# A change to a kernel

A Trainium2 kernel in raw Bass. Each change is traced through the code before it is run; then its result is given, and at the end why.

## The inputs

From the reference program:

~~~python
kernel_name = 'mk_seq_preln_d1_jaxref_r8_4b14d4'
_drawn_inputs = setup_inputs
def setup_inputs(seed: int=0):
    np.random.seed(seed)
    _w = jnp.asarray
    def _L0_attn_setup():
        import jax, jax.numpy as jnp
        import numpy as np
        HEADS = 16
        def _fm(t):
            return jax.nn.elu(t) + 1.0
        key = jax.random.key(seed)
        ks = jax.random.split(key, 9)
        B, N, D = (4, 1024, 128)
        s = 1.0 / np.sqrt(D)
        return {'x': jax.random.normal(ks[0], (B, N, D), dtype=jnp.float32), 'wq': jax.random.normal(ks[1], (D, D), dtype=jnp.float32) * s, 'bq': jnp.zeros((D,), dtype=jnp.float32), 'wk': jax.random.normal(ks[2], (D, D), dtype=jnp.float32) * s, 'bk': jnp.zeros((D,), dtype=jnp.float32), 'wv': jax.random.normal(ks[3], (D, D), dtype=jnp.float32) * s, 'bv': jnp.zeros((D,), dtype=jnp.float32), 'wo': jax.random.normal(ks[4], (D, D), dtype=jnp.float32) * s, 'bo': jnp.zeros((D,), dtype=jnp.float32)}
    _L0_attn_in = _L0_attn_setup()
    def _L0_ffn_setup():
        import jax, jax.numpy as jnp
        import numpy as np
        B, S, D, E, F = (2, 256, 128, 8, 512)
        key = jax.random.key(seed)
        ks = jax.random.split(key, 4)
        return {'hidden_states': jax.random.normal(ks[0], (B, S, D), dtype=jnp.float32), 'Wr': jax.random.normal(ks[1], (D, E), dtype=jnp.float32) * (1.0 / np.sqrt(D)), 'W1': jax.random.normal(ks[2], (E, D, F), dtype=jnp.float32) * (1.0 / np.sqrt(D)), 'b1': jnp.zeros((E, F), dtype=jnp.float32), 'W2': jax.random.normal(ks[3], (E, F, D), dtype=jnp.float32) * (1.0 / np.sqrt(F)), 'b2': jnp.zeros((E, D), dtype=jnp.float32)}
    _L0_ffn_in = _L0_ffn_setup()
    _d = {'L0_attn_x': _L0_attn_in['x'], 'L0_attn_wq': _L0_attn_in['wq'], 'L0_attn_bq': _L0_attn_in['bq'], 'L0_attn_wk': _L0_attn_in['wk'], 'L0_attn_bk': _L0_attn_in['bk'], 'L0_attn_wv': _L0_attn_in['wv'], 'L0_attn_bv': _L0_attn_in['bv'], 'L0_attn_wo': _L0_attn_in['wo'], 'L0_attn_bo': _L0_attn_in['bo'], 'L0_ffn_Wr': _L0_ffn_in['Wr'], 'L0_ffn_W1': _L0_ffn_in['W1'], 'L0_ffn_b1': _L0_ffn_in['b1'], 'L0_ffn_W2': _L0_ffn_in['W2'], 'L0_ffn_b2': _L0_ffn_in['b2']}
    _x0 = _d['L0_attn_x']
    _d['L0_attn_x'] = jax.random.normal(jax.random.fold_in(jax.random.key(seed), 1), (4, 512, 128), dtype=_x0.dtype)
    del _x0
    return _d
def setup_inputs(seed=0):
    import zlib
    import numpy as np
    out = dict(_drawn_inputs(seed))
    spreads = {'L0_attn_bq': (0.0, 2.0),
     'L0_attn_bk': (0.0, 2.0),
     'L0_attn_bv': (0.0, 0.1),
     'L0_attn_bo': (0.0, 0.1),
     'L0_ffn_b1': (0.0, 0.314),
     'L0_ffn_b2': (0.0, 0.1)}
    factors = {}
    for name, (base, spread) in spreads.items():
        noise = np.random.default_rng([zlib.crc32(name.encode()), seed]).standard_normal(out[name].shape)
        drawn = base * np.exp(spread * noise) if base else spread * noise
        out[name] = jnp.asarray(drawn.astype(out[name].dtype))
    for name, factor in factors.items():
        out[name] = (out[name] * factor).astype(out[name].dtype)
    return out
~~~

## The kernel

This version passes the check below. Parts that the changes do not touch are left out, as marked.

~~~python
from contextlib import ExitStack
import concourse.bass as bass
from concourse import mybir
F32 = mybir.dt.float32
F16 = mybir.dt.float16
BF16 = mybir.dt.bfloat16
I32 = mybir.dt.int32
U32 = mybir.dt.uint32
ALU = mybir.AluOpType
ACT = mybir.ActivationFunctionType
AX_X = mybir.AxisListType.X
P = 128
HEADS = 16
LN_EPS = 1e-5
DEN_EPS = 1e-6
WARM_START = (8, 3)
WARM_LAST = (2, 9, 2, 12)
def preln_linear_attention_moe(nc, x, wcat, bias, W1, b1, W2, b2, out):
    B, N, D = x.shape
    E, _, F = W1.shape
    assert D == P and N % P == 0 and F % P == 0
    J = N // P
    T = B * J
    TOK = B * N
    HD = D // HEADS
    FC = F // P
    SLOT_TILES = T + E - 1
    AHEAD = (2, J)
    BEHIND = (2, J)
    def sure(blocks):
        return -(-(blocks * P - E * (P - 1)) // P)
    EARLY = sure((B - 1) * J)
    LATE = SLOT_TILES - EARLY
    RING = 4
    W1_RING = EARLY
    HB_ACT = 3
    GROUP = 4
    H_RING = 4
    SHIFTED, SCALE, PROB, NUMBER = D, D + 1, D + 2, D + 3
    ROW = D + 4
    REGION = TOK
    REGION_SHIFT = 11
    DE = D + E
    ND = D + HEADS
    VW = E + ND
    CNT = J * E
    SKIP = 2 * TOK
    WQ, WK, WR, WV, WO, WOR, BO = 0, D, 2 * D, 2 * D + E, 3 * D + E, 4 * D + E, 4 * D + 2 * E
    QUAD = 32
    BANK = 512
    NEAREST = 1.5 * 2 ** 23
    LV = max(len(AHEAD), len(BEHIND))
    SEG = LV * E - 1
    assert REGION == 1 << REGION_SHIFT and REGION >= TOK and E & (E - 1) == 0
    with ExitStack() as ctx:
        def sb(name, shape, dt=F32):
            return ctx.enter_context(nc.sbuf_tensor(name, shape, dt))
        def sem(name):
            return ctx.enter_context(nc.semaphore(name))
        rows_dram = nc.dram_tensor("routed_rows", [(E + 1) * REGION, ROW], F32, kind="Internal").ap()
        x_sb = sb("x_sb", [P, T, D])
        w_sb = sb("w_sb", [P, BO + 1])
        w1_sb = sb("w1_sb", [P, E, F])
# ... lines 64 to 79 left out
        before = sb("before", [P, P], F16)
# ... lines 81 to 113 left out
        rows = sb("rows", [P, T, ROW])
# ... lines 115 to 118 left out
        first = sb("first", [P, T])
        onehot = sb("onehot", [P, T, E], F16)
        total = sb("total", [P, B, E], F16)
        lms = sb("lms", [P, T, E])
        ex = sb("ex", [P, T, E])
        exsum = sb("exsum", [P, T])
        rk_m = sb("rk_m", [P, T, E])
        rank = sb("rank", [P, T])
        slot_at = sb("slot_at", [P, T], I32)
# ... lines 128 to 158 left out
        w1_st = sb("w1_st", [P, W1_RING, F])
        hid = sb("hid", [P, 2, FC, P])
        psum = ctx.enter_context(nc.psum_tensor("psum", [P, 8 * BANK], F32))
        def bank(i, start=0, size=BANK):
            return psum[:, i * BANK + start:i * BANK + start + size]
# ... lines 164 to 169 left out
        rk_ps = [bank(5 if b < B - 2 else 0, 0, J * E) for b in range(B)]
# ... lines 171 to 184 left out
        ALONE = (0, SLOT_TILES - 1)
# ... lines 186 to 189 left out
        b1_in, b2_in, w1_in, w2_in = sem("b1_in"), sem("b2_in"), sem("w1_in"), sem("w2_in")
# ... lines 191 to 207 left out
        xlg_s, xlg_last = sem("xlg_s"), sem("xlg_last")
        att_mm, x1_s, lg_s = sem("att_mm"), sem("x1_s"), sem("lg_s")
# ... lines 210 to 212 left out
        lms_s, ex_s, exsum_s, prob_s = sem("lms_s"), sem("ex_s"), sem("exsum_s"), sem("prob_s")
        rk_mm, rkm_s, rank_s, slot_at_s, number_s = sem("rk_mm"), sem("rkm_s"), sem("rank_s"), sem("slot_at_s"), sem("number_s")
        parts_of = [(J,)] * (B - 2) + [AHEAD, BEHIND]
        rows_out = [[sem(f"rows_out{b}_{g}") for g in range(len(parts_of[b]))] for b in range(B)]
        pads_out, nm2_s = sem("pads_out"), sem("nm2_s")
        steps_s, early_ch, late_ch, early_expert, early_start, late_expert, late_start = (
            sem("steps_s"), sem("early_ch"), sem("late_ch"), sem("early_expert"), sem("early_start"), sem("late_expert"),
            sem("late_start"))
        slot_in = [sem(f"slot_in{i}") for i in range(SLOT_TILES)]
        y_out = sem("y_out")
        h_s, tT_mm, tT_s, w1_s, w1a_s = sem("h_s"), sem("tT_mm"), sem("tT_s"), sem("w1_s"), sem("w1a_s")
        ha_s = sem("ha_s")
        half_mm, hid_mm, hid_s, y_mm, xb_s, y_s = sem("half_mm"), sem("hid_mm"), sem("hid_s"), sem("y_mm"), sem("xb_s"), sem("y_s")
        block = ctx.enter_context(nc.Block())
        x_v = x.rearrange("b (p j) d -> b p j d", j=J)
        out_flat = out.rearrange("b n d -> (b n) d")
        xs = slice(0, D)
        def part_of(b, j):
            return min(g for g, end in enumerate(parts_of[b]) if end > j)
        def tiles(b):
            return slice(b * J, (b + 1) * J)
        def tile_values(engine, table, top, cols=slice(None)):
            return nc.values_load_multi_w_load_instructions(
                table[0:1, cols], engines=[engine], min_val=0, max_val=top,
                skip_runtime_bounds_check_because="sums of counts of tokens and tiles, which the shapes bound")[1]
        def late_values(engine, i):
            g = i - EARLY
            return tile_values(engine, expert_b, E - 1, slice(g, min(g + GROUP, LATE)))
        def late_group(i):
            return EARLY <= i < SLOT_TILES and (i - EARLY) % GROUP == 0
        @block.sync
        def _(sp):
            sp.dma_start(x_sb[:, 0:J // 2, :], x_v[0][:, 0:J // 2, :]).then_inc(x0_in[0], 16)
            sp.dma_start(bias_in[:], bias).then_inc(bias_in_s, 16)
            for b in range(1, B):
                sp.dma_start(x_sb[:, tiles(b), :], x_v[b]).then_inc(x_in[b], 16)
            sp.dma_start(b1_sb[:], b1).then_inc(b1_in, 16)
            for h in range(2):
                es = slice(h * E // 2, (h + 1) * E // 2)
                sp.dma_start(w1_sb[:, es, :], W1[es].rearrange("e d f -> d e f")).then_inc(w1_in, 16)
            for c in range(FC):
                sp.dma_start(w2_sb[c][:], W2[:, c * P:(c + 1) * P, :].rearrange("e p d -> p e d")).then_inc(w2_in, 16)
            sp.dma_start(b2_sb[:], b2.rearrange("e d -> (e d)").partition_broadcast(P)).then_inc(b2_in, 16)
            sp.wait_ge(number_s, 2)
            sp.dma_start(rows_dram.rearrange("(r n) c -> r n c", n=REGION)[0:E, REGION - P:, :].rearrange("r p c -> p r c"),
                         pad_rows[:].unsqueeze(1).broadcast_to([P, E, ROW])).then_inc(pads_out, 16)
            def rows_there(b, ends, i):
                low = EARLY if b == B - 1 else 0
                for g, end in enumerate(ends):
                    begin = ends[g - 1] if g else 0
                    first_tile = max(low, sure(b * J + begin)) if g else low
                    if i == first_tile:
                        sp.wait_ge(rows_out[b][g], 16 * (end - begin))
            sp.wait_ge(early_start, 1)
            at = tile_values(mybir.EngineType.SP, start_a, (E + 1) * REGION - P)
            sp.wait_ge(pads_out, 16)
            for b in range(B - 2):
                sp.wait_ge(rows_out[b][0], 16 * J)
            for i in range(EARLY):
                rows_there(B - 2, AHEAD, i)
                sp.dma_start(slot[:, i, :], rows_dram[bass.ds(at[i], P), :]).then_inc(slot_in[i], 16)
            sp.wait_ge(late_start, 1)
            ends = [0] + list(range(2, LATE, GROUP)) + [LATE]
            for low, high in zip(ends, ends[1:]):
                at = tile_values(mybir.EngineType.SP, start_b, (E + 1) * REGION - P, slice(low, high))
                for i in range(EARLY + low, EARLY + high):
                    rows_there(B - 1, BEHIND, i)
                    sp.dma_start(slot[:, i, :], rows_dram[bass.ds(at[i - EARLY - low], P), :]).then_inc(slot_in[i], 16)
            sp.wait_ge(y_out, 16 * SLOT_TILES)
        @block.gpsimd
        def _(pool):
            n = [0]
            def cleared(ins):
                n[0] += 1
                ins.then_inc(pool_set, 1)
                pool.wait_ge(pool_set, n[0])
            def select(t, pattern, cm, op, fill, base=0):
                return pool.affine_select(out=t, in_=t, compare_op=op, fill=fill, base=base, pattern=pattern,
                                          channel_multiplier=cm)
# ... lines 292 to 296 left out
            pool.memset(v_sb[:, :, DE:VW], 1.0).then_inc(dve_const, 1)
            pool.memset(rows[:, :, D:ROW], 0.0).then_inc(dve_const, 1)
            pool.memset(pad_rows[:], 0.0).then_inc(dve_const, 1)
            pool.memset(ones16[:], 1.0).then_inc(ones16_s, 1)
            cleared(pool.memset(head_mask[:], 1.0))
            def ln1(b):
                pool.wait_ge(mv1_s, J * (b + 1))
                if b >= 2:
                    pool.tensor_scalar(ve1[:, tiles(b)], mv1[:, tiles(b), 1], LN_EPS, None, ALU.add).then_inc(ve1_s, 1)
                pool.tensor_scalar(nm1[:, tiles(b)], mv1[:, tiles(b), 0], -1.0, None, ALU.mult).then_inc(nm1_s, 1)
                if b == 0:
                    pool.wait_ge(half_s, 1)
                pool.wait_ge(ve1_s, b + 1)
                pool.tensor_tensor(rs1[:, tiles(b)], ve1[:, tiles(b)], minus_half[:], ALU.pow).then_inc(rs1_s, 1)
                pool.wait_ge(nm1_s, b + 1)
                pool.wait_ge(rs1_s, b + 1)
                pool.tensor_tensor(nmr1[:, tiles(b)], nm1[:, tiles(b)], rs1[:, tiles(b)], ALU.mult).then_inc(nmr1_s, 1)
            def x_logits(b):
                pool.wait_ge(v_s, b + 1)
                pool.tensor_tensor(x_lg[:, tiles(b), :], v_sb[:, tiles(b), 0:E],
                                   sd1[:, tiles(b)].unsqueeze(2).broadcast_to([P, J, E]), ALU.mult).then_inc(xlg_s, 1)
            def ln2(b):
                pool.wait_ge(ve2_s, b + 1)
                pool.tensor_tensor(rows[:, tiles(b), SCALE], ve2[:, tiles(b)], minus_half[:], ALU.pow).then_inc(rs2_s, 1)
            def scatter_rows(b, js):
                pool.wait_ge(slot_at_s, b + 1)
                pool.wait_ge(prob_s, b + 1)
                pool.wait_ge(nm2_s, b + 1)
                for j in js:
                    t = b * J + j
                    pool.indirect_dma_start(
                        out=rows_dram, out_offset=bass.IndirectOffsetOnAxis(ap=slot_at[:, t:t + 1].bitcast(U32), axis=0),
                        in_=rows[:, t, :], in_offset=None, bounds_check=(E + 1) * REGION - 1, oob_is_err=False)\
                        .then_inc(rows_out[b][part_of(b, j)], 16)
            def scatter_output(i):
                pool.wait_ge(y_s, i + 1)
                pool.indirect_dma_start(
                    out=out_flat,
                    out_offset=bass.IndirectOffsetOnAxis(ap=slot[:, i, NUMBER:NUMBER + 1].bitcast(U32), axis=0),
                    in_=slot[:, i, xs], in_offset=None, bounds_check=TOK - 1, oob_is_err=False)\
                    .then_inc(y_out, 16)
# ... lines 338 to 346 left out
            ln1(3)
            pool.tensor_tensor(sd1[:], ve1[:], rs1[:], ALU.mult).then_inc(sd1_s, 1)
            pool.wait_ge(sd1_s, 1)
            cleared(pool.memset(before[:], 1.0))
# ... lines 351 to 369 left out
            pool.memset(ones_e[:], 1.0).then_inc(tables_s, 1)
            pool.memset(take_incl[:], 0.0).then_inc(tables_s, 1)
            pool.memset(level_a[:], 0.0).then_inc(tables_s, 1)
            cleared(pool.memset(past_steps[:], float(REGION)))
            for g in range(1, LV):
                pool.memset(past_steps[:, :, g * E - 1:g * E], float(REGION - E * REGION)).then_inc(tables_s, 1)
            pool.wait_ge(number_s, 1)
            x_logits(1)
            ln2(0)
            pool.wait_ge(pads_out, 16)
            scatter_rows(0, range(2))
            x_logits(2)
            ln2(1)
            scatter_rows(0, range(2, J))
            scatter_rows(1, range(2))
            ln2(2)
            scatter_rows(1, range(2, J))
            scatter_rows(2, range(J))
            ln2(3)
# ... lines 389 to 392 left out
        def _(act):
# ... lines 394 to 400 left out
            def normalise(b, js):
                act.wait_ge(x_in[b] if b else x0_in[1], 16)
                act.wait_ge(nmr1_s, b + 1)
                for t in [b * J + j for j in js]:
                    act.activation(xn[:, t, :], x_sb[:, t, :], ACT.Identity, bias=nmr1[:, t:t + 1],
                                   scale=rs1[:, t:t + 1]).then_inc(xn_s, 1)
            def copy_xnT(b):
                act.wait_ge(xnT_mm, b + 1)
                j0 = 0 if b else J // 2
                act.copy(xnT[:, b * J + j0:(b + 1) * J, :],
                         xnT_ps[:, j0 * P:].rearrange("p (j d) -> p j d", d=P)).then_inc(xnT_s, 1)
            def exp_q(b):
                act.wait_ge(q_mm, b + 1)
                act.activation(e_q[:, b % 2, :], q_ps, ACT.Exp, bias=-1.0).then_inc(eq_s, 1)
            def exp_k(b):
                act.wait_ge(k_mm, b + 1)
                act.activation(e_k[:, b % 2 * J:(b % 2 + 1) * J, :], k_ps.rearrange("p (j d) -> p j d", j=J),
                               ACT.Exp, bias=-1.0).then_inc(ek_s, 1)
            def copy_v(b):
                act.wait_ge(v_mm, b + 1)
                act.copy(v_sb[:, tiles(b), 0:DE], v_ps).then_inc(v_s, 1)
            def copy_scT(b):
                act.wait_ge(scT_mm, b + 1)
                act.copy(scT[:, tiles(b), :], scT_ps.rearrange("p (j d) -> p j d", j=J)).then_inc(scT_s, 1)
            def add_eps(b):
                act.wait_ge(nd_mm, b + 1)
                if b == 0:
                    act.wait_ge(eps_s, 1)
                act.activation(den[:, tiles(b), :], nd_ps[:, :, D:ND], ACT.Identity, bias=den_eps[:]).then_inc(den_s, 1)
            def exp_logits(b):
                if b >= 1:
                    act.wait_ge(lms_s, b)
                    act.activation(ex[:, tiles(b), :], lms[:, tiles(b), :], ACT.Exp).then_inc(ex_s, 1)
                    return
                act.wait_ge(lm_s, b + 1)
                act.wait_ge(rs2_s, b + 1)
                for t in range(b * J, (b + 1) * J):
                    act.activation(ex[:, t, :], lm[:, t, :], ACT.Exp, scale=rows[:, t, SCALE:SCALE + 1],
                                   accum_out=exsum[:, t:t + 1]).then_inc(exsum_s, 1)
            normalise(0, range(J // 2, J))
            copy_xnT(0)
# ... lines 442 to 448 left out
            def last_x_logits():
                act.wait_ge(sd1_s, 1)
                act.wait_ge(v_s, B)
                for t in range((B - 1) * J, B * J):
                    act.activation(x_lg[:, t, :], v_sb[:, t, 0:E], ACT.Identity, scale=sd1[:, t:t + 1])\
                        .then_inc(xlg_last, 1)
            def stage_w1(i):
                act.copy(w1_st[:, i, :],
                         w1_sb[:].rearrange("p e f -> p (e f)")[:, bass.ds(expert[i] * F, F)]).then_inc(w1a_s, 1)
            for s in range(1, B - 1):
                normalise(s + 1, range(J))
# ... lines 460 to 467 left out
            add_eps(B - 2)
            exp_q(B - 1)
            exp_logits(B - 3)
            copy_scT(B - 2)
            exp_k(B - 1)
            copy_v(B - 1)
            last_x_logits()
            exp_logits(B - 2)
            add_eps(B - 1)
            copy_scT(B - 1)
            act.wait_ge(early_expert, 1)
            expert = list(tile_values(mybir.EngineType.Activation, expert_a, E - 1))
            act.wait_ge(w1_in, 32)
            for i in range(W1_RING):
                stage_w1(i)
            def normal_rows(i):
                act.wait_ge(slot_in[i], 16)
                act.activation(hb[:, i % H_RING, :], slot[:, i, xs], ACT.Identity, bias=slot[:, i, SHIFTED:SHIFTED + 1],
                               scale=slot[:, i, SCALE:SCALE + 1]).then_inc(ha_s, 1)
            def copy_tT(i):
                act.wait_ge(tT_mm, i + 1)
                act.copy(tT[:, i % RING, :], tT_ps[i % 2][:, 0:P]).then_inc(tT_s, 1)
            def gelu(i):
                for c in range(FC):
                    src = hid2_ps if i in ALONE and c >= FC // 2 else hid_ps[i % 2]
                    if i in ALONE and c == 0:
                        act.wait_ge(half_mm, 1 + ALONE.index(i))
                    elif c == (FC // 2 if i in ALONE else 0):
                        act.wait_ge(hid_mm, i + 1)
                    act.activation(hid[:, i % 2, c, :], src[:, c * P:(c + 1) * P], ACT.Gelu,
                                   bias=b1_sb[:, bass.ds(expert[i] * FC + c, 1)]).then_inc(hid_s, 1)
            act.wait_ge(b1_in, 16)
            normal_rows(0)
            normal_rows(1)
            copy_tT(0)
            exp_logits(B - 1)
            act.preload_act_table(ACT.Gelu)
            normal_rows(2)
            copy_tT(1)
            gelu(0)
            for i in range(SLOT_TILES):
                if i + 2 < SLOT_TILES:
                    copy_tT(i + 2)
                if i + 1 == EARLY:
                    act.wait_ge(late_expert, 1)
                if late_group(i + 1):
                    expert += late_values(mybir.EngineType.Activation, i + 1)
                if i + 1 < SLOT_TILES:
                    gelu(i + 1)
        @block.vector
        def _(dve):
# ... lines 519 to 529 left out
            def moments1(b):
                for t in range(b * J, (b + 1) * J):
                    if b == 0 and t % 2 == 0:
                        dve.wait_ge(x0_in[t // 2], 16)
                    elif b and t % J == 0:
                        dve.wait_ge(x_in[b], 16)
                    dve.bn_stats(st1[:, t, :], x_sb[:, t, :]).then_inc(st1_s, 1)
                for t in range(b * J, (b + 1) * J):
                    dve.wait_ge(st1_s, t + 1)
                    dve.bn_aggr(mv1[:, t, :], st1[:, t, :]).then_inc(mv1_s, 1)
            def bias_parts():
                c = [0]
                def step(ins):
                    c[0] += 1
                    ins.then_inc(bias_ch, 1)
                    dve.wait_ge(bias_ch, c[0])
# ... lines 546 to 557 left out
                def step(ins):
                    c[0] += 1
                    ins.then_inc(bo_ch, 1)
                    dve.wait_ge(bo_ch, c[0])
# ... lines 562 to 568 left out
            def feature_q(b):
                dve.wait_ge(eq_s, b + 1)
                dve.scalar_tensor_tensor(out=qT[:, b, :], in0=e_q[:, b % 2, :], scalar=1.0, in1=q_ps, op0=ALU.min,
                                         op1=ALU.max).then_inc(q_s, 1)
            def feature_k(b):
                dve.wait_ge(ek_s, b + 1)
                dve.scalar_tensor_tensor(out=k_sb[:, tiles(b), :], in0=e_k[:, b % 2 * J:(b % 2 + 1) * J, :], scalar=1.0,
                                         in1=k_ps.rearrange("p (j d) -> p j d", j=J), op0=ALU.min, op1=ALU.max)\
                    .then_inc(k_s, 1)
            def head_blocks(b):
                dve.wait_ge(ks_mm, b + 1)
                if b == 0:
                    dve.wait_ge(hmask_s, 2)
                dve.tensor_tensor(kvd[:, b, :], ks_ps, head_mask[:], ALU.mult).then_inc(kvd_s, 1)
            def inverse(b):
                dve.wait_ge(den_s, b + 1)
                dve.reciprocal(zed[:, tiles(b), :], den[:, tiles(b), :]).then_inc(zed_s, 1)
            def attend(b):
                dve.wait_ge(zed_s, b + 1)
                dve.tensor_tensor(sc[:, tiles(b), :].rearrange("p j (h e) -> p j h e", e=HD),
                                  nd_ps[:, :, 0:D].rearrange("p j (h e) -> p j h e", e=HD),
                                  zed[:, tiles(b), :].unsqueeze(3).broadcast_to([P, J, HEADS, HD]), ALU.mult)\
                    .then_inc(sc_s, 1)
            def residual(b):
                dve.wait_ge(att_mm, b + 1)
                dve.tensor_tensor(rows[:, tiles(b), xs], att_ps[:, :, xs], x_sb[:, tiles(b), :], ALU.add)\
                    .then_inc(x1_s, 1)
                dve.wait_ge(xlg_last if b == B - 1 else xlg_s, J if b == B - 1 else b + 1)
                dve.tensor_tensor(lg[:, tiles(b), :], att_ps[:, :, D:DE], x_lg[:, tiles(b), :], ALU.add)\
                    .then_inc(lg_s, 1)
            def moments2(b):
                dve.wait_ge(x1_s, b + 1)
                for t in range(b * J, (b + 1) * J):
                    dve.bn_stats(st2[:, t, :], rows[:, t, xs]).then_inc(st2_s, 1)
                for t in range(b * J, (b + 1) * J):
                    dve.wait_ge(st2_s, t + 1)
                    dve.bn_aggr(rows[:, t, SHIFTED:SHIFTED + 2], st2[:, t, :]).then_inc(mv2_s, 1)
                dve.wait_ge(mv2_s, J * (b + 1))
                dve.tensor_scalar(ve2[:, tiles(b)], rows[:, tiles(b), SCALE], LN_EPS, None, ALU.add).then_inc(ve2_s, 1)
            def route(b):
                ts = tiles(b)
                dve.wait_ge(lg_s, b + 1)
                dve.tensor_reduce(lmax[:, ts], lg[:, ts, :], AX_X, ALU.max).then_inc(lmax_s, 1)
                dve.wait_ge(lmax_s, b + 1)
                dve.tensor_tensor(lm[:, ts, :], lg[:, ts, :], lmax[:, ts].unsqueeze(2).broadcast_to([P, J, E]),
                                  ALU.subtract).then_inc(lm_s, 1)
            def first_best(b):
                ts = tiles(b)
                dve.wait_ge(lm_s, b + 1)
                if b == 0:
                    dve.wait_ge(region_s, 1)
                dve.scalar_tensor_tensor(out=pick[:, ts, :], in0=lm[:, ts, :], scalar=0.0, in1=region[:],
                                         op0=ALU.is_equal, op1=ALU.mult).then_inc(pick_s, 1)
                dve.wait_ge(pick_s, b + 1)
                dve.tensor_reduce(first[:, ts], pick[:, ts, :], AX_X, ALU.max).then_inc(first_s, 1)
            def choose(b):
                ts = tiles(b)
                dve.wait_ge(first_s, b + 1)
                dve.tensor_tensor(onehot[:, ts, :], region[:], first[:, ts].unsqueeze(2).broadcast_to([P, J, E]),
                                  ALU.is_equal).then_inc(onehot_s, 1)
            def totals(b):
                ts = tiles(b)
                dve.wait_ge(onehot_s, b + 1)
                with nc.allow_low_precision(reason="counts up to the tiles of a batch"):
                    dve.tensor_reduce(total[:, b, :], onehot[:, ts, :].rearrange("p j e -> p e j"), AX_X, ALU.add)\
                        .then_inc(total_s, 1)
            def scaled_logits(b):
                ts = tiles(b)
                dve.wait_ge(rs2_s, b + 1)
                dve.wait_ge(lm_s, b + 1)
                dve.tensor_tensor(lms[:, ts, :], lm[:, ts, :], rows[:, ts, SCALE:SCALE + 1].broadcast_to([P, J, E]),
                                  ALU.mult).then_inc(lms_s, 1)
            def shifts(b):
                ts = tiles(b)
                dve.wait_ge(rs2_s, b + 1)
                dve.scalar_tensor_tensor(out=rows[:, ts, SHIFTED], in0=rows[:, ts, SHIFTED], scalar=-1.0,
                                         in1=rows[:, ts, SCALE], op0=ALU.mult, op1=ALU.mult).then_inc(nm2_s, 1)
            def top_probability(b):
                if b == 0:
                    dve.wait_ge(exsum_s, J)
                else:
                    dve.wait_ge(ex_s, b)
                    dve.tensor_reduce(exsum[:, tiles(b)], ex[:, tiles(b), :], AX_X, ALU.add).then_inc(exsum_s, 1)
                    dve.wait_ge(exsum_s, J + b)
                dve.reciprocal(rows[:, tiles(b), PROB], exsum[:, tiles(b)]).then_inc(prob_s, 1)
            def slots(b):
                ts = tiles(b)
                dve.wait_ge(rk_mm, b + 1)
                dve.tensor_tensor(rk_m[:, ts, :], rk_ps[b].rearrange("p (j e) -> p j e", j=J),
                                  onehot[:, ts, :], ALU.mult).then_inc(rkm_s, 1)
                dve.wait_ge(rkm_s, b + 1)
                dve.tensor_reduce(rank[:, ts], rk_m[:, ts, :], AX_X, ALU.add).then_inc(rank_s, 1)
                dve.wait_ge(rank_s, b + 1)
                dve.scalar_tensor_tensor(out=slot_at[:, ts], in0=first[:, ts], scalar=float(REGION), in1=rank[:, ts],
                                         op0=ALU.mult, op1=ALU.add).then_inc(slot_at_s, 1)
            moments1(0)
            def variance(b):
                dve.wait_ge(mv1_s, J * (b + 1))
                dve.tensor_scalar(ve1[:, tiles(b)], mv1[:, tiles(b), 1], LN_EPS, None, ALU.add).then_inc(ve1_s, 1)
            def normalise(b):
                dve.wait_ge(rs1_s, b + 1)
                for t in range(b * J, b * J + J // 2):
                    dve.tensor_scalar(xn[:, t, :], x_sb[:, t, :], mv1[:, t, 0:1], rs1[:, t:t + 1], ALU.subtract,
                                      ALU.mult).then_inc(xnv_s, 1)
            variance(0)
            bias_parts()
# ... lines 675 to 726 left out
            def early_step(ins):
                c[0] += 1
                return ins.then_inc(early_ch, 1)
            def early(n):
                dve.wait_ge(early_ch, n)
            SA = len(AHEAD) * E
            dve.wait_ge(tables_s, 6 + LV - 1)
            early_step(dve.tensor_scalar(level_a[:, E:], cnt_a_ps, NEAREST, -NEAREST, ALU.add, ALU.add))
            dve.wait_ge(ex_s, B - 2)
            dve.tensor_reduce(exsum[:, tiles(B - 2)], ex[:, tiles(B - 2), :], AX_X, ALU.add).then_inc(exsum_s, 1)
            early(1)
            early_step(dve.tensor_tensor(width_a[:], level_a[:, E:], level_a[:, 0:SA], ALU.subtract))
            dve.wait_ge(exsum_s, J + B - 2)
            dve.reciprocal(rows[:, tiles(B - 2), PROB], exsum[:, tiles(B - 2)]).then_inc(prob_s, 1)
            early(2)
            early_step(dve.tensor_tensor_scan(incl_a[:], ones_e[:, 0:SA], width_a[:], 0.0, ALU.mult, ALU.add))
# ... lines 743 to 757 left out
            early(10)
            dve.tensor_tensor(start_a[:], stepped_an[:], tile_row0[:, 0:EARLY], ALU.add).then_inc(early_start, 1)
            early_step(dve.tensor_reduce(level_b[:, 0:E], take_part[:].rearrange("p (l e) -> p e l", e=E), AX_X, ALU.add))
            dve.wait_ge(early_start, 1)
            dve.tensor_scalar(expert_a[:], start_a[:], REGION_SHIFT, E - 1, ALU.logical_shift_right, ALU.bitwise_and)\
                .then_inc(early_expert, 1)
            early(11)
            early_step(dve.tensor_scalar(take_rows[:], level_b[:, 0:1], float(P), None, ALU.mult))
            early(12)
            dve.wait_ge(early_expert, 1)
            expert = list(tile_values(mybir.EngineType.DVE, expert_a, E - 1))
            residual(B - 1)
            moments2(B - 1)
            route(B - 1)
            first_best(B - 1)
            choose(B - 1)
            scaled_logits(B - 1)
            slots(B - 1)
            shifts(B - 1)
            top_probability(B - 1)
            def stage_w1(i):
                dve.wait_ge(hid_mm, i - W1_RING + 1)
                dve.tensor_copy(w1_st[:, i % W1_RING, :],
                                w1_sb[:].rearrange("p e f -> p (e f)")[:, bass.ds(expert[i] * F, F)]).then_inc(w1_s, 1)
            def normal_rows(i):
                dve.wait_ge(slot_in[i], 16)
                if i >= H_RING:
                    dve.wait_ge(tT_mm, i - H_RING + 1)
                dve.tensor_scalar(hb[:, i % H_RING, :], slot[:, i, xs], slot[:, i, SCALE:SCALE + 1],
                                  slot[:, i, SHIFTED:SHIFTED + 1], ALU.mult, ALU.add).then_inc(h_s, 1)
            def add_bias(i):
                dve.scalar_tensor_tensor(out=slot[:, i, xs], in0=b2_sb[:, bass.ds(expert[i] * D, D)],
                                         scalar=slot[:, i, PROB:PROB + 1], in1=slot[:, i, xs],
                                         op0=ALU.mult, op1=ALU.add).then_inc(xb_s, 1)
                if i >= EARLY:
                    at = slot[:, i, NUMBER:NUMBER + 1].bitcast(I32)
                    dve.tensor_tensor(at, at, skip_row[:, i - EARLY:i - EARLY + 1], ALU.max)
            def output_rows(i):
                dve.wait_ge(y_mm, i + 1)
                dve.wait_ge(xb_s, i + 1)
                dve.scalar_tensor_tensor(out=slot[:, i, xs], in0=y_ps[i % 2][:, 0:D], scalar=slot[:, i, PROB:PROB + 1],
                                         in1=slot[:, i, xs], op0=ALU.mult, op1=ALU.add).then_inc(y_s, 1)
            n = [0]
            def late_step(ins):
                n[0] += 1
                ins.then_inc(late_ch, 1)
            def late(k):
                dve.wait_ge(late_ch, k)
            SB = len(BEHIND) * E
# ... lines 807 to 819 left out
                                               in1=past_steps[:, :, 0:SB - 1], op0=ALU.mult, op1=ALU.add))
            normal_rows(HB_ACT)
            late(8)
            late_step(dve.tensor_tensor(stepped_b[:], past_b[:].unsqueeze(1).broadcast_to([P, 2, LATE, SB - 1]),
                                        step_b[:].unsqueeze(2).broadcast_to([P, 2, LATE, SB - 1]), ALU.mult))
            late_step(dve.tensor_scalar(last_first[:], count_b[:, 0:1], float(P), float(REGION - P) - 0.5 * (P - 1),
                                        ALU.mult, ALU.add))
            late(9)
            late_step(dve.tensor_reduce(stepped_n[:], stepped_b[:], AX_X, ALU.add))
            dve.wait_ge(b2_in, 16)
            add_bias(0)
            late(11)
            late_step(dve.scalar_tensor_tensor(out=start_own[:], in0=stepped_n[:, 0, :], scalar=take_rows[:],
                                               in1=tile_row0[:, 0:LATE], op0=ALU.add, op1=ALU.add))
            output_rows(0)
            late(12)
            dve.scalar_tensor_tensor(out=start_b[:], in0=stepped_n[:, 1, :], scalar=last_first[:],
                                     in1=start_own[:], op0=ALU.add, op1=ALU.min).then_inc(late_start, 1)
            dve.tensor_scalar(expert_b[:], start_own[:], REGION_SHIFT, E - 1, ALU.logical_shift_right,
                              ALU.bitwise_and).then_inc(late_expert, 1)
            normal_rows(HB_ACT + 1)
            dve.wait_ge(late_start, 1)
            late_step(dve.tensor_tensor(again[:], start_b[:], start_own[:], ALU.subtract))
            add_bias(1)
            late(13)
            late_step(dve.tensor_scalar(skip_row[:], again[:], part_no[:], float(-SKIP), ALU.add, ALU.mult))
            late(14)
            dve.wait_ge(late_expert, 1)
            for i in range(SLOT_TILES):
                if i:
# ... lines 850 to 860 left out
        def _(pe):
            def normalised_T(b):
# ... lines 863 to 867 left out
                if b >= 4:
                    pe.wait_ge(rkm_s, b - 3)
                for j in range(J):
                    if b >= 2:
# ... lines 872 to 881 left out
            def product_ks(b):
                pe.wait_ge(k_s, b + 1)
                pe.wait_ge(v_s, b + 1)
                if b == 0:
                    pe.wait_ge(dve_const, 1)
                for j in range(J):
                    t = b * J + j
                    last = pe.matmul(ks_ps, k_sb[:, t, :], v_sb[:, t, E:VW], start=j == 0, stop=j == J - 1)
                last.then_inc(ks_mm, 1)
# ... lines 891 to 909 left out
            def product_k(b, js=range(J)):
                if js[0] == 0:
                    if b >= 1:
                        pe.wait_ge(kvd_s, b)
                    pe.matmul(k_ps, sel[:, 1, :], bias_rows[:, E:E + D].unsqueeze(1).broadcast_to([P, J, D]),
                              start=True, stop=False)
                for j in js:
                    last = pe.matmul(k_ps[:, j * D:(j + 1) * D], xnT[:, b * J + j, :], w_sb[:, WK:WK + D],
                                     start=False, stop=j == J - 1)
                if j == J - 1:
                    last.then_inc(k_mm, 1)
            def product_v(b):
                if b >= 1:
                    pe.wait_ge(v_s, b)
                pe.matmul(v_ps[:, 0:J - 1, :], sel[:, 2, :],
                          bias_rows[:, 0:DE].unsqueeze(1).broadcast_to([P, J - 1, DE]), start=True, stop=False)
                pe.matmul(v_ps[:, J - 1, :], sel[:, 2, :], bias_rows[:, 0:DE], start=True, stop=False)
                for j in range(J):
                    last = pe.matmul(v_ps[:, j, :], xnT[:, b * J + j, :], w_sb[:, WR:WR + DE], start=False,
                                     stop=j >= J - 2)
                last.then_inc(v_mm, 1)
# ... lines 931 to 945 left out
            def scores_T(b):
                pe.wait_ge(sc_s, b + 1)
                if b >= 1:
                    pe.wait_ge(x1_s, b)
                    pe.wait_ge(lg_s, b)
                for j in range(J):
                    last = pe.transpose(scT_ps[:, j * P:(j + 1) * P], sc[:, b * J + j, :], ident[:])
                last.then_inc(scT_mm, 1)
            def product_o(b):
                pe.wait_ge(scT_s, b + 1)
                pe.matmul(att_ps[:, 0, :], sel[:, 3, :], bias_rows[:, E:E + DE], start=True, stop=False)
                pe.matmul(att_ps[:, 1:J, :], sel[:, 3, :],
                          bias_rows[:, E:E + DE].unsqueeze(1).broadcast_to([P, J - 1, DE]), start=True, stop=False)
                for j in range(J):
                    last = pe.matmul(att_ps[:, j, :], scT[:, b * J + j, :], w_sb[:, WO:WO + DE], start=False,
                                     stop=j in (0, J - 1))
                last.then_inc(att_mm, 1)
            def rank_sums(b):
                if b == 0:
                    pe.wait_ge(before_s, 1)
                    pe.wait_ge(ones16_s, 4)
                else:
                    pe.wait_ge(rkm_s, b)
                if b < B - 2:
                    pe.wait_ge(sc_s, b + 2)
                pe.wait_ge(onehot_s, b + 1)
                if b:
                    pe.wait_ge(total_s, b)
                if b == B - 1:
                    pe.wait_ge(early_ch, 1)
                t0 = b * J
                rk = rk_ps[b]
                pe.matmul(rk, before[:], onehot[:, tiles(b), :].rearrange("p j e -> p (j e)"), start=True, stop=False)
                for a in range(b):
                    pe.matmul(rk.rearrange("p (j e) -> p j e", e=E), ones16[:],
                              total[:, a:a + 1, :].broadcast_to([P, J, E]), start=False, stop=False)
                for j in range(J - 1):
                    last = pe.matmul(rk[:, (j + 1) * E:].rearrange("p (j e) -> p j e", e=E), ones16[:],
                                     onehot[:, t0 + j:t0 + j + 1, :].broadcast_to([P, J - 1 - j, E]), start=False,
                                     stop=j == J - 2)
                if b == B - 2:
                    last = counts(b, cnt_a_ps, round_a, AHEAD)
                if b == B - 1:
                    last = counts(b, cnt_b_ps, round_b, BEHIND + BEHIND[-1:] * len(BEHIND))
                last.then_inc(rk_mm, 1)
            def counts(b, cnt, rounding, ends):
                g3 = cnt.rearrange("p (g e) -> p g e", e=E)
                pe.matmul(cnt, part16[:], rounding[:], start=True, stop=False)
                for a in range(b):
                    pe.matmul(g3, part16[:], total[:, a:a + 1, :].broadcast_to([P, len(ends), E]), start=False, stop=False)
                for j in range(J):
                    g = min(k for k in range(len(ends)) if ends[k] > j)
                    last = pe.matmul(g3[:, g:, :], part16[:],
                                     onehot[:, b * J + j:b * J + j + 1, :].broadcast_to([P, len(ends) - g, E]),
                                     start=False, stop=j == J - 1)
                return last
            def keep_warm(n, dst):
                for _ in range(n):
                    pe.matmul(dst, ones_bf[:, 0:P], ones_bf[:], start=True, stop=True)
# ... lines 1005 to 1050 left out
            def slots_T(i):
                if i >= 2:
                    pe.wait_ge(tT_s, i - 1)
                if i < HB_ACT:
                    pe.wait_ge(ha_s, i + 1)
                else:
                    pe.wait_ge(h_s, i - HB_ACT + 1)
                pe.transpose(tT_ps[i % 2][:, 0:P], hb[:, i % H_RING, :], ident[:]).then_inc(tT_mm, 1)
            def hidden(i):
                pe.wait_ge(tT_s, i + 1)
                if i < W1_RING:
                    pe.wait_ge(w1a_s, i + 1)
                else:
                    pe.wait_ge(w1_s, i - W1_RING + 1)
                if i >= 2:
                    pe.wait_ge(hid_s, (i - 1) * FC)
                for c in range(FC):
                    dst = hid2_ps if i in ALONE and c >= FC // 2 else hid_ps[i % 2]
                    last = pe.matmul(dst[:, c * P:(c + 1) * P], w1_st[:, i % W1_RING, c * P:(c + 1) * P],
                                     tT[:, i % RING, :], start=True, stop=True)
                    if i in ALONE and c == FC // 2 - 1:
                        last.then_inc(half_mm, 1)
                last.then_inc(hid_mm, 1)
            def down(i):
                if i == 0:
# ... lines 1076 to 1079 left out
                    pe.wait_ge(y_s, i - 1)
                for c in range(FC):
                    if i in ALONE and c % (FC // 2) == 0:
                        pe.wait_ge(hid_s, i * FC + c + FC // 2)
                    last = pe.matmul(y_ps[i % 2][:, 0:D], hid[:, i % 2, c, :],
                                     w2_sb[c][:].rearrange("p e d -> p (e d)")[:, bass.ds(expert[i] * D, D)],
                                     start=c == 0, stop=c == FC - 1)
                last.then_inc(y_mm, 1)
            slots_T(0)
            rank_sums(B - 1)
            slots_T(1)
            hidden(0)
            for i in range(SLOT_TILES):
                late_rows = i + 2 in (EARLY, EARLY + 1)
                if i + 2 < SLOT_TILES and not late_rows:
                    slots_T(i + 2)
                if i + 1 < SLOT_TILES:
                    hidden(i + 1)
                if late_rows:
                    slots_T(i + 2)
                if i == EARLY:
                    pe.wait_ge(late_expert, 1)
# ... lines 1102 to 1104 left out
_INS = ['L0_attn_x', 'L0_attn_wq', 'L0_attn_bq', 'L0_attn_wk', 'L0_attn_bk', 'L0_attn_wv', 'L0_attn_bv', 'L0_attn_wo',
        'L0_attn_bo', 'L0_ffn_Wr', 'L0_ffn_W1', 'L0_ffn_b1', 'L0_ffn_W2', 'L0_ffn_b2']
def layout(inputs):
    import numpy as _np
    x, wq, bq, wk, bk, wv, bv, wo, bo, Wr, W1, b1, W2, b2 = [_np.ascontiguousarray(inputs[name]) for name in _INS]
    E, F = b1.shape
# ... lines 1111 to 1120 left out
def kernel(**inputs):
# ... lines 1122 to 1126 left out
    for name, a in layout(inputs).items():
        arrays[f"in_{name}_dram"] = a
        args.append(nc.dram_tensor(f"in_{name}_dram", a.shape, _mybir.dt.from_np(a.dtype), kind="ExternalInput").ap())
    shape = inputs['L0_attn_x'].shape
    args.append(nc.dram_tensor("out_0_dram", shape, _mybir.dt.float32, kind="ExternalOutput").ap())
# ... lines 1132 to 1135 left out
~~~

## The check

Each version is built for the chip and then run in the instruction-level simulator with its race detector on. The run must end, and the outputs must be finite and agree with the reference within bounds. A version can fail by a data race, a semaphore race, a deadlock, NaN or inf, wrong values, a read of memory that it has not written, or a refusal by the build. The simulator fills memory that was never written with NaN and refuses most reads of bytes that still belong to an earlier tile. The race detector takes semaphore waits and drains, with what follows from them, as order. Queue order serves between TensorE's matmuls and transposes, except in the row-tile case below; on another engine it does not order a compute instruction's write after an earlier compute instruction's read, whatever the distance. It also counts as data races, when nothing orders them, two engines on one PSUM bank and 32-partition quadrant, reads included; two matmuls from different row tiles of one tiling mode into one bank and quadrant; and two Pool instructions in which different Q7 cores both read or both write the same 16 partitions, the cores being counted from each operand's start partition. A wait on an engine's compute instruction covers its earlier compute instructions. Most reads of SBUF or PSUM bytes last written under another tensor's name are refused, padding included.

## Change 1, to the kernel above

~~~diff
--- before.py
+++ after.py
@@ -14,7 +14,7 @@
 LN_EPS = 1e-5
 DEN_EPS = 1e-6
 WARM_START = (8, 3)
-WARM_LAST = (2, 9, 2, 12)
+WARM_LAST = (2, 9, 2, 8)
 def preln_linear_attention_moe(nc, x, wcat, bias, W1, b1, W2, b2, out):
     B, N, D = x.shape
     E, _, F = W1.shape
@@ -25,7 +25,7 @@
     HD = D // HEADS
     FC = F // P
     SLOT_TILES = T + E - 1
-    AHEAD = (2, J)
+    AHEAD = (1, 2, J)
     BEHIND = (2, J)
     def sure(blocks):
         return -(-(blocks * P - E * (P - 1)) // P)
@@ -34,12 +34,13 @@
     RING = 4
     W1_RING = EARLY
     HB_ACT = 3
+    W1_ACT = 3
     GROUP = 4
     H_RING = 4
     SHIFTED, SCALE, PROB, NUMBER = D, D + 1, D + 2, D + 3
     ROW = D + 4
-    REGION = TOK
-    REGION_SHIFT = 11
+    REGION = 2 * TOK
+    REGION_SHIFT = 12
     DE = D + E
     ND = D + HEADS
     VW = E + ND
@@ -51,7 +52,7 @@
     NEAREST = 1.5 * 2 ** 23
     LV = max(len(AHEAD), len(BEHIND))
     SEG = LV * E - 1
-    assert REGION == 1 << REGION_SHIFT and REGION >= TOK and E & (E - 1) == 0
+    assert REGION == 1 << REGION_SHIFT and REGION >= TOK + P and E & (E - 1) == 0
     with ExitStack() as ctx:
         def sb(name, shape, dt=F32):
             return ctx.enter_context(nc.sbuf_tensor(name, shape, dt))
@@ -221,7 +222,7 @@
         slot_in = [sem(f"slot_in{i}") for i in range(SLOT_TILES)]
         y_out = sem("y_out")
         h_s, tT_mm, tT_s, w1_s, w1a_s = sem("h_s"), sem("tT_mm"), sem("tT_s"), sem("w1_s"), sem("w1a_s")
-        ha_s = sem("ha_s")
+        ha_s, exp_ch = sem("ha_s"), sem("exp_ch")
         half_mm, hid_mm, hid_s, y_mm, xb_s, y_s = sem("half_mm"), sem("hid_mm"), sem("hid_s"), sem("y_mm"), sem("xb_s"), sem("y_s")
         block = ctx.enter_context(nc.Block())
         x_v = x.rearrange("b (p j) d -> b p j d", j=J)
@@ -265,13 +266,13 @@
                         sp.wait_ge(rows_out[b][g], 16 * (end - begin))
             sp.wait_ge(early_start, 1)
             at = tile_values(mybir.EngineType.SP, start_a, (E + 1) * REGION - P)
-            sp.wait_ge(pads_out, 16)
             for b in range(B - 2):
                 sp.wait_ge(rows_out[b][0], 16 * J)
             for i in range(EARLY):
                 rows_there(B - 2, AHEAD, i)
                 sp.dma_start(slot[:, i, :], rows_dram[bass.ds(at[i], P), :]).then_inc(slot_in[i], 16)
             sp.wait_ge(late_start, 1)
+            sp.wait_ge(pads_out, 16)
             ends = [0] + list(range(2, LATE, GROUP)) + [LATE]
             for low, high in zip(ends, ends[1:]):
                 at = tile_values(mybir.EngineType.SP, start_b, (E + 1) * REGION - P, slice(low, high))
@@ -376,7 +377,6 @@
             pool.wait_ge(number_s, 1)
             x_logits(1)
             ln2(0)
-            pool.wait_ge(pads_out, 16)
             scatter_rows(0, range(2))
             x_logits(2)
             ln2(1)
@@ -474,11 +474,12 @@
             last_x_logits()
             exp_logits(B - 2)
             add_eps(B - 1)
+            act.preload_act_table(ACT.Gelu)
             copy_scT(B - 1)
             act.wait_ge(early_expert, 1)
             expert = list(tile_values(mybir.EngineType.Activation, expert_a, E - 1))
             act.wait_ge(w1_in, 32)
-            for i in range(W1_RING):
+            for i in range(W1_ACT):
                 stage_w1(i)
             def normal_rows(i):
                 act.wait_ge(slot_in[i], 16)
@@ -500,10 +501,10 @@
             normal_rows(0)
             normal_rows(1)
             copy_tT(0)
-            exp_logits(B - 1)
-            act.preload_act_table(ACT.Gelu)
+            copy_tT(1)
             normal_rows(2)
-            copy_tT(1)
+            act.wait_ge(lms_s, B - 1)
+            act.activation(ex[:, tiles(B - 1), :], lms[:, tiles(B - 1), :], ACT.Tanh, scale=0.5).then_inc(ex_s, 1)
             gelu(0)
             for i in range(SLOT_TILES):
                 if i + 2 < SLOT_TILES:
@@ -661,6 +662,28 @@
                 dve.wait_ge(rank_s, b + 1)
                 dve.scalar_tensor_tensor(out=slot_at[:, ts], in0=first[:, ts], scalar=float(REGION), in1=rank[:, ts],
                                          op0=ALU.mult, op1=ALU.add).then_inc(slot_at_s, 1)
+            def last_slots_and_probability():
+                b = B - 1
+                ts = tiles(b)
+                dve.wait_ge(rk_mm, B)
+                dve.tensor_tensor(rk_m[:, ts, :], rk_ps[b].rearrange("p (j e) -> p j e", j=J),
+                                  onehot[:, ts, :], ALU.mult).then_inc(rkm_s, 1)
+                dve.wait_ge(ex_s, b)
+                dve.tensor_scalar(ex[:, ts, :], ex[:, ts, :], -1.0, 1.0, ALU.mult, ALU.add).then_inc(exp_ch, 1)
+                dve.wait_ge(rkm_s, B)
+                dve.tensor_reduce(rank[:, ts], rk_m[:, ts, :], AX_X, ALU.add).then_inc(rank_s, 1)
+                dve.wait_ge(exp_ch, 1)
+                dve.reciprocal(ex[:, ts, :], ex[:, ts, :]).then_inc(exp_ch, 1)
+                dve.wait_ge(rank_s, B)
+                dve.scalar_tensor_tensor(out=slot_at[:, ts], in0=first[:, ts], scalar=float(REGION), in1=rank[:, ts],
+                                         op0=ALU.mult, op1=ALU.add).then_inc(slot_at_s, 1)
+                dve.wait_ge(exp_ch, 2)
+                dve.tensor_scalar(ex[:, ts, :], ex[:, ts, :], 2.0, -1.0, ALU.mult, ALU.add).then_inc(exp_ch, 1)
+                shifts(b)
+                dve.wait_ge(exp_ch, 3)
+                dve.tensor_reduce(exsum[:, ts], ex[:, ts, :], AX_X, ALU.add).then_inc(exsum_s, 1)
+                dve.wait_ge(exsum_s, J + b)
+                dve.reciprocal(rows[:, ts, PROB], exsum[:, ts]).then_inc(prob_s, 1)
             moments1(0)
             def variance(b):
                 dve.wait_ge(mv1_s, J * (b + 1))
@@ -766,19 +789,21 @@
             early(12)
             dve.wait_ge(early_expert, 1)
             expert = list(tile_values(mybir.EngineType.DVE, expert_a, E - 1))
+            def stage_w1(i):
+                if i >= W1_RING:
+                    dve.wait_ge(hid_mm, i - W1_RING + 1)
+                dve.tensor_copy(w1_st[:, i % W1_RING, :],
+                                w1_sb[:].rearrange("p e f -> p (e f)")[:, bass.ds(expert[i] * F, F)]).then_inc(w1_s, 1)
+            dve.wait_ge(w1_in, 32)
+            for i in range(W1_ACT, EARLY):
+                stage_w1(i)
             residual(B - 1)
             moments2(B - 1)
             route(B - 1)
             first_best(B - 1)
             choose(B - 1)
             scaled_logits(B - 1)
-            slots(B - 1)
-            shifts(B - 1)
-            top_probability(B - 1)
-            def stage_w1(i):
-                dve.wait_ge(hid_mm, i - W1_RING + 1)
-                dve.tensor_copy(w1_st[:, i % W1_RING, :],
-                                w1_sb[:].rearrange("p e f -> p (e f)")[:, bass.ds(expert[i] * F, F)]).then_inc(w1_s, 1)
+            last_slots_and_probability()
             def normal_rows(i):
                 dve.wait_ge(slot_in[i], 16)
                 if i >= H_RING:
@@ -826,17 +851,17 @@
                                         ALU.mult, ALU.add))
             late(9)
             late_step(dve.tensor_reduce(stepped_n[:], stepped_b[:], AX_X, ALU.add))
-            dve.wait_ge(b2_in, 16)
-            add_bias(0)
             late(11)
             late_step(dve.scalar_tensor_tensor(out=start_own[:], in0=stepped_n[:, 0, :], scalar=take_rows[:],
                                                in1=tile_row0[:, 0:LATE], op0=ALU.add, op1=ALU.add))
-            output_rows(0)
             late(12)
             dve.scalar_tensor_tensor(out=start_b[:], in0=stepped_n[:, 1, :], scalar=last_first[:],
                                      in1=start_own[:], op0=ALU.add, op1=ALU.min).then_inc(late_start, 1)
             dve.tensor_scalar(expert_b[:], start_own[:], REGION_SHIFT, E - 1, ALU.logical_shift_right,
                               ALU.bitwise_and).then_inc(late_expert, 1)
+            dve.wait_ge(b2_in, 16)
+            add_bias(0)
+            output_rows(0)
             normal_rows(HB_ACT + 1)
             dve.wait_ge(late_start, 1)
             late_step(dve.tensor_tensor(again[:], start_b[:], start_own[:], ALU.subtract))
@@ -1058,10 +1083,13 @@
                 pe.transpose(tT_ps[i % 2][:, 0:P], hb[:, i % H_RING, :], ident[:]).then_inc(tT_mm, 1)
             def hidden(i):
                 pe.wait_ge(tT_s, i + 1)
-                if i < W1_RING:
+                if i == 0:
+                    pe.wait_ge(x1_s, B)
+                    pe.wait_ge(lg_s, B)
+                if i < W1_ACT:
                     pe.wait_ge(w1a_s, i + 1)
                 else:
-                    pe.wait_ge(w1_s, i - W1_RING + 1)
+                    pe.wait_ge(w1_s, i - W1_ACT + 1)
                 if i >= 2:
                     pe.wait_ge(hid_s, (i - 1) * FC)
                 for c in range(FC):
@@ -1086,9 +1114,9 @@
                                      start=c == 0, stop=c == FC - 1)
                 last.then_inc(y_mm, 1)
             slots_T(0)
-            rank_sums(B - 1)
             slots_T(1)
             hidden(0)
+            rank_sums(B - 1)
             for i in range(SLOT_TILES):
                 late_rows = i + 2 in (EARLY, EARLY + 1)
                 if i + 2 < SLOT_TILES and not late_rows:
~~~

### Trace

1. The diff, hunk by hunk.
 - `WARM_LAST` ends in 8: filler matmul counts.
 - `AHEAD = (1, 2, J)`: `LV`, `SEG`, `parts_of`, `rows_out[2]`, `cnt_a_ps`, `round_a`, the early step tables.
 - `W1_ACT = 3`; `REGION` 4096, shift 12; the assertion; semaphore `exp_ch`.
 - SP: the `pads_out` wait moves from before the early tiles to before the late ones. Pool: its `pads_out` wait goes.
 - ACT: the Gelu preload moves earlier, stages 0..2 only, `copy_tT(1)` precedes `normal_rows(2)`, and Tanh replaces the last Exp.
 - DVE: `last_slots_and_probability`; `stage_w1` defined earlier and called for 3 and 4; `add_bias(0)` and `output_rows(0)` moved later.
 - PE: `hidden(0)` gains waits on `x1_s` and `lg_s`, the `w1_s` offset changes, and `rank_sums(B - 1)` follows `hidden(0)`.

2. Constants: B=4, N=512, J=4, T=16, TOK=2048, E=8, SLOT_TILES=23. `sure(12)` = ceil((1536-1016)/128) = 5, so EARLY=5, LATE=18, W1_RING=5. LV becomes 3 and SEG 23. `tables_s` gets two increments from `range(1, LV)`, and the DVE wait `6 + LV - 1` becomes 8, so both follow LV. The resets land on columns 7 and 15 of `past_steps`. The late side uses `0:SB - 1` = 15 columns, so column 15 is outside it.

3. Do the early waits still cover the early tiles? `rows_there(2, (1,2,4), i)`: part 0 at i=0, waiting for 16. Part 1: `sure(9)` = ceil(136/128) = 2. Part 2: `sure(10)` = ceil(264/128) = 3. Tiles 0 and 1 need nine blocks, and nine guarantee two full tiles; tile 2 waits for the second part, tile 3 for 32 of the third. `part_of(2, j)` gives 0, 1, 2, 2, so the increments are 16, 16, 32. `counts` puts j=0 in g=0, j=1 in g=1, j=2 and 3 in g=2. The order matches. The sizes of `ones_e`, `level_a`, `round_a` and `cnt_a_ps` are in omitted lines.

4. What does the doubled REGION do to addresses? `slot_at = first * REGION + rank` is below 9*4096 = 36864, exact in fp32, and the table has (E+1)*REGION rows. `start >> 12 & 7` recovers the expert while the offset stays below 4096. `past_steps` uses REGION and REGION - E*REGION, `last_first` uses REGION - P, and the scatter bound and the maximum for loaded values use (E+1)*REGION. All follow the name.

5. Can pads now meet scattered rows? Pads occupy offsets 3968..4095 of regions 0..7; ranks reach at most 2047. Earlier, a rank of 1920 or more could land on pads, which is what the Pool wait guarded. With the larger region the two write disjoint rows. Could the detector treat an indirect scatter as the whole table? The starting version already reads tile 0 after `rows_out[2][0]` while the scatters of the second part may be in flight, and passes; whole-table treatment would report that.

6. Do early tiles read pads or unwritten rows? `start_a` is a region step plus multiples of P, over counts rounded to whole tiles, so early tiles are full. `start_b` is the minimum of `start_own` and a term with `REGION - P`: a short expert begins before its own region, in the preceding tail of pads. Only late tiles do that, and `sp.wait_ge(pads_out, 16)` precedes all of them on SP. The gap of 1920 rows between TOK and the pads is not reached, because a partial tile is pulled back to end at its count.

7. The Tanh replacement. With t = tanh(x/2), 2/(1-t) - 1 = (1+t)/(1-t) = e^x. `lms` is at most 0, so t lies in (-1, 0] and 1-t in [1, 2): no division by zero. The largest logit gives exactly 1, so the sum is at least about 1. Absolute error near 1e-7 is harmless. ACT waits `lms_s` for 3, the total from batches 1..3, and then raises `ex_s` to 3, for which DVE waits.

8. The DVE chain: `ex` is rewritten in place three times. Each rewrite raises `exp_ch`, and the waits 1, 2, 3 come before the next access. The Trainium skill's VectorE page says the drain does not make a same-engine read-after-write safe, so these waits matter, and each is present. `exsum_s` gets 4 from batch 0, then one for each of batches 1, 2 and 3, giving 7 = J + b. `rkm_s`, `rank_s`, `slot_at_s`, `nm2_s` and `prob_s` each get their one increment.

9. Weight staging: ACT raises `w1a_s` to 3, and `hidden(0..2)` wait 1..3. DVE raises `w1_s` for i=3, 4 and then for 5 onward; `hidden(3)` waits 1, `hidden(4)` 2, `hidden(5)` 3. DVE waits `w1_in` 32 before its first read, and `expert` has five entries then. Slot 5 % 5 = 0 is reused only after `hid_mm` reaches 1. `w1_st` rows 3 and 4 have a writer before their reader.

10. Is there a cycle? PE: `slots_T(0)`, `slots_T(1)` wait `ha_s` 1, 2, which come after `slot_in[0]`, `slot_in[1]`. `hidden(0)` waits `tT_s` 1, `w1a_s` 1, `x1_s` 4, `lg_s` 4. DVE produces the last two in `residual(3)` before waiting for `rk_mm` 4; `residual(3)` needs `att_mm` 4, whose `scT_s` 4 ACT gives before its expert load. `rank_sums(3)` then needs `onehot_s` 4, also ahead of DVE's wait. ACT's `copy_tT(1)` needs only `slots_T(1)`; `normal_rows(2)` needs batch 2's second part, scattered by Pool before `ln2(3)`; `lms_s` 3 needs `ln2(3)`. No wait points backwards.

11. PSUM after the reorder. `rk_ps[3]` is bank 0. In the old order DVE read it while PE could already run `slots_T(1)` and `hidden(0)` with no wait on `rkm_s`; the passing check therefore implies that neither uses bank 0. So `copy_tT(1)` and `gelu(0)`, which may now overlap `rank_sums(3)`, read other banks. What did the old position give beyond that? `onehot_s` 4 implied that `residual(3)` had finished with `att_ps`. `hidden(0)` now waits explicitly for `x1_s` and `lg_s`. `slots_T(1)` no longer has that protection, and the bank of `tT_ps[1]` is in an omitted line: if it shared an `att_ps` bank, this would be a race. Nothing printed shows that it does.

12. The moved `add_bias(0)` writes `slot[:, 0]`, which ACT read in `normal_rows(0)`. `rk_mm` 4 follows `slots_T(0)` and `slots_T(1)` on PE, so it covers `ha_s` 2, for `add_bias(1)` as well. `output_rows(0)` waits `y_mm` 1 and `xb_s` 1. The `late_ch` numbering is unchanged, since neither moved call is a `late_step`. `down(0)`'s first wait is omitted, but DVE has now done more of its late steps before waiting for `y_mm`, not fewer.

13. Tables: Exp's last use, `exp_logits(B - 2)`, precedes the preload. The Trainium skill's ScalarE page says a missing function gives wrong results but that the compiler inserts the needed loads; Tanh sits between the preload and Gelu, so the worst case there is an extra load.

14. Weighing: the counts, addresses, chains and waits agree. The riskiest new access is `slots_T(1)` without the `att_ps` protection, its bank unseen; the riskiest printed one is the scatter beside the pad write, closed by `REGION >= TOK + P`. The forecast is a pass, with a PSUM data race as the remaining alternative.

Verdict before the run: it passes the check (chance of passing: 77 in 100).

### Result

The version passed the check. It also gave the right result on a Trainium2 chip.

## Why change 1 passed

A near version failed with a data race:

~~~text
PsumBankConflict: PSUM bank conflict (core 0): PE WRITE(psum) and the earlier DVE READ(psum) both use PSUM bank 7, partitions 0-31, and nothing orders them: the earlier instruction is DVE instruction #173 and engine PE is only synchronized with DVE instructions through #168.
Prior Instruction I-1727 : DVE TensorTensor wait:S[xlg_last]>=4 out=[dt.float32@lg_set+96:[[128, 128], [1, 32]]] in=[dt.float32@psum_set+3576:[[4096, 128], [136, 4], [1, 8]], dt.float32@x_lg_set+96:[[128, 128], [1, 32]]] op=AluOpType.add  update:S[lg_s]++1
[cut]
~~~

From that version to this one:

~~~diff
--- before.py
+++ after.py
@@ -1084,4 +1084,7 @@
             def hidden(i):
                 pe.wait_ge(tT_s, i + 1)
+                if i == 0:
+                    pe.wait_ge(x1_s, B)
+                    pe.wait_ge(lg_s, B)
                 if i < W1_ACT:
                     pe.wait_ge(w1a_s, i + 1)
~~~

The easiest place to break is the move of `rank_sums(B - 1)` behind `hidden(0)`. In the starting kernel it stood ahead of `hidden(0)`, and its `pe.wait_ge(onehot_s, b + 1)` at batch 3 came after DVE's `residual(B - 1)`, so it also showed that DVE had finished with `att_ps`. After the move, nothing printed puts such a wait before `hidden(0)` unless that function carries one.

This version does: `pe.wait_ge(x1_s, B)` and `pe.wait_ge(lg_s, B)` at `i == 0`. The near version differs only by those two waits. Its DVE side is the add that waits `xlg_last` for 4 and raises `lg_s`, which is the second instruction of `residual(B - 1)`. It reads four tiles 136 apart from offset 3576. The second starts at 3712, inside bank 7, which begins at 3584. PE was synchronized with DVE only through #168, and that read is #173.

The PE write is cut. It is a matmul of `hidden(0)`, into `hid_ps[0]` or `hid2_ps`, whose banks are left out: the added waits order only what follows them on PE, and `rank_sums(B - 1)`, which comes next, waits `onehot_s` itself. The rule comes from the task's check and the message, and the PSUM page agrees: two engines on one bank and quadrant need an order, whichever columns they touch. `lg_s` follows `x1_s` on DVE, so the `lg_s` wait alone covers both reads.

The trace in hindsight. The forecast was right. Step 11 decided it: it saw that `onehot_s` had shown `residual(3)` to be done with `att_ps` and that `hidden(0)` now waits `x1_s` and `lg_s` itself. Step 14 ranked `slots_T(1)` and the scatter above this access; the near version shows that the move of `rank_sums(B - 1)` behind `hidden(0)` was the real risk. Step 11's open doubt about `tT_ps[1]` is settled for the checker by the pass. Steps 3 and 6 rest on left-out table and tail-start lines, step 11 on unseen banks, and it did not weigh the bank of `cnt_b_ps`, which `rank_sums(B - 1)` also writes.

To carry over. When a block is moved later on a queue, list what its waits proved for the instructions it used to precede, and check that each one touching a PSUM bank that another engine reads still has a wait for that read.
